# A change to a kernel

A Trainium2 kernel in raw Bass. Each change is traced through the code before it is run; then its result is given, and at the end why.

## The inputs

From the reference program:

~~~python
kernel_name = 'mk_gnn_preln_d4_gnn_r32_c4aa19'
~~~

The reference program's inputs, by name, type and shape:

~~~text
x: float32 [3125, 128]
src: int32 [53125]
dst: int32 [53125]
edge_type_16: int32 [53125]
edge_type_4: int32 [53125]
edge_weight: float32 [53125]
edge_weight1: float32 [53125, 1]
L0_gnn_W_agg: float32 [128, 256]
L0_gnn_b_agg: float32 [128]
L0_gnn_gamma: float32 [128]
L0_gnn_beta: float32 [128]
L1_gnn_W1: float32 [2, 128, 128]
L1_gnn_root1: float32 [128, 128]
L1_gnn_b1: float32 [128]
L1_gnn_W2: float32 [2, 128, 128]
L1_gnn_root2: float32 [128, 128]
L1_gnn_b2: float32 [128]
L2_gnn_Wr1: float32 [4, 128, 64]
L2_gnn_br1: float32 [4, 64]
L2_gnn_Wr2: float32 [4, 64, 64]
L2_gnn_br2: float32 [4, 64]
L2_gnn_Wr3: float32 [4, 64, 128]
L2_gnn_br3: float32 [4, 128]
L2_gnn_Wn1: float32 [640, 64]
L2_gnn_bn1: float32 [64]
L2_gnn_Wn2: float32 [64, 64]
L2_gnn_bn2: float32 [64]
L2_gnn_Wn3: float32 [64, 128]
L2_gnn_bn3: float32 [128]
L3_gnn_W_rel: float32 [3, 16, 128, 128]
L3_gnn_b_rel: float32 [3, 128]
L3_gnn_W_loop: float32 [3, 128, 128]
L3_gnn_W_gat: float32 [3, 128, 128]
L3_gnn_attn_l: float32 [3, 4, 32]
L3_gnn_attn_r: float32 [3, 4, 32]
L3_gnn_b_gat: float32 [3, 128]
L3_gnn_W_fuse: float32 [256, 128]
L3_gnn_b_fuse: float32 [128]
L3_gnn_W_gate: float32 [129, 128]
L3_gnn_b_gate: float32 [128]
~~~

## The kernel

This version passes the check below. Parts that the changes do not touch are left out, as marked.

~~~python
from contextlib import ExitStack
import concourse.bass as bass
from concourse import mybir
P = 128
F32 = mybir.dt.float32
I32 = mybir.dt.int32
ALU = mybir.AluOpType
ACT = mybir.ActivationFunctionType
AX_X = mybir.AxisListType.X
N = 3125
D = 128
E = 53125
NT = 26
NP = NT * P
TPG = 4
GE = TPG * P
# ... lines 17 to 19 left out
WIN = P
RING = 4
TURNS = NG // RING
R4, R16 = 4, 16
H, DH = 4, 32
HID = 64
LAYERS = 3
# ... lines 27 to 29 left out
ROW = 2 * D + H
PARTS = 3
# ... lines 32 to 46 left out
    def sb(self, name, shape, dt=F32):
        return self.stack.enter_context(self.nc.sbuf_tensor(f"{self.name}_{name}", shape, dt))
    def ps(self, name, shape, dt=F32):
# ... lines 50 to 56 left out
class Link:
    def __init__(self, eng, sem, before=0):
        self.eng, self.sem, self.before, self.n = eng, sem, before, 0
# ... lines 60 to 62 left out
    def join(self):
        self.eng.wait_ge(self.sem, self.before + self.n)
# ... lines 65 to 77 left out
def load_phase(nc, n, a):
    with Phase(nc, "load") as ph:
# ... lines 80 to 88 left out
        def bcast(v):
            return v.rearrange("(o d) -> o d", o=1).to_broadcast([P, D])
# ... lines 91 to 115 left out
        for l in range(LAYERS):
            for side, w in enumerate(("L3_gnn_attn_l", "L3_gnn_attn_r")):
                plain.append((n.attn[:, l, side, :], a[w][l].rearrange("h (d o) -> o (h d)", o=1).to_broadcast([P, D])))
# ... lines 119 to 134 left out
        with nc.allow_non_contiguous_dma(reason="bias vectors, one element per partition"), nc.Block() as block:
# ... lines 136 to 149 left out
            def _(dve):
# ... lines 151 to 158 left out
                nc.vector.tensor_copy(n.iota[:, :], iota_i[:, :]).then_inc(made, 1)
                dve.wait_ge(built, 3)
                nc.vector.tensor_copy(n.identb[:, :], n.ident[:, :]).then_inc(made, 1)
            @block.gpsimd
            def _(pool):
                nc.gpsimd.memset(n.ident[:, :], 0.0).then_inc(built, 1)
                nc.gpsimd.iota(iota_i[:, :], pattern=[[1, P]], base=0, channel_multiplier=0).then_inc(built, 1)
# ... lines 166 to 171 left out
                sel = n.selh[:, :].rearrange("q (h d) -> q h d", d=DH)
                for k in range(4):
                    nc.gpsimd.affine_select(out=sel, in_=sel, compare_op=ALU.not_equal, fill=1.0, base=-H * k,
                                            pattern=[[-1, H], [0, DH]], channel_multiplier=1).then_inc(built, 1)
                    nc.gpsimd.affine_select(out=n.gmask[:, :], in_=n.gmask[:, :], compare_op=ALU.not_equal, fill=1.0, base=-k,
                                            pattern=[[-H, RING]], channel_multiplier=1).then_inc(built, 1)
                    pool.wait_ge(built, 2 * k + 7)
            @block.tensor
            def _(pe):
# ... lines 181 to 184 left out
                nc.tensor.matmul(wt[:, 2, :], n.selh[0:H, :], n.selh[0:H, :], start=True, stop=True).then_inc(turned, 1)
def edge_phase(nc, n, flag_table):
    with Phase(nc, "edge") as ph:
        link_sem, ready, turned, taken = ph.sem("link"), ph.sem("ready"), ph.sem("turned"), ph.sem("taken")
# ... lines 189 to 191 left out
        dstl = ph.sb("dstl", [P, GE])
# ... lines 193 to 201 left out
        fields = [f[:, 0, :], idx4[:, :], idx16[:, :], dstl[:, :], n.erow_w[:, 1, :]]
        cols = [n.c_src, n.c_i4, n.c_i16, n.c_dstl, n.c_u]
        with nc.Block() as block:
            @block.vector
            def _(dve):
# ... lines 207 to 209 left out
                link.mark(v.scalar_tensor_tensor(out=idx16[:, :], in0=f[:, 0, :], scalar=float(R16), in1=f[:, 2, :], op0=ALU.mult, op1=ALU.add))
                link.mark(v.scalar_tensor_tensor(out=idx4[:, :], in0=f[:, 0, :], scalar=float(R4), in1=f[:, 3, :], op0=ALU.mult, op1=ALU.add))
                link.mark(v.tensor_copy(ends[:, 0, :], f[:, 1, 0:1].to_broadcast([P, P])))
                link.mark(v.tensor_copy(ends[:, 1, :], f[:, 1, GE - 1:GE].to_broadcast([P, P])))
                link.mark(v.tensor_scalar(ends[:, 2, :], f[:, 1, 0:1].to_broadcast([P, P]), float(NP - WIN), None, ALU.min))
                link.join()
                link.mark(v.tensor_scalar(dstl[:, :], f[:, 1, :], ends[:, 2, 0:1], None, ALU.subtract))
# ... lines 217 to 232 left out
                link.mark(v.tensor_tensor(same[:, 0, 1:GR], fl[:, 0, 1:GR], fl[:, 1, 0:GR - 1], ALU.is_equal))
                link.mark(v.tensor_tensor(same[:, 1, :], fl[:, 0, :], fl[:, 1, :], ALU.is_equal))
# ... lines 235 to 239 left out
                link(v.tensor_scalar(n.seg[:, :, :], n.seg[:, :, :], -1.0, BIG, ALU.add, ALU.mult))
            @block.sync
            def _(sp):
                sp.wait_ge(ready, 1)
                out = flag_table.rearrange("(g h) e -> h g e", h=H)
                for h in range(H):
                    sp.dma_start(out[h, :, 0:GE], rf[:, :]).then_inc(stored, 16)
                    sp.dma_start(out[h, :, GE:2 * GE], rb[:, :]).then_inc(stored, 16)
                sp.wait_ge(stored, 16 * 2 * H)
# ... lines 249 to 259 left out
def norm_steps(nc, ph, link, dve, src, cen, sum_, sq, root, var_ready, root_ready):
# ... lines 261 to 265 left out
    for i, c in enumerate(CH):
        t = slice(c[0], c[0] + c[1])
        mean = sum_[:, 1, t].unsqueeze(2).to_broadcast([P, c[1], D])
        link(v.tensor_tensor(chunk3(cen, c), chunk3(src, c), mean, ALU.subtract))
        link(v.tensor_tensor(sq[:, 0:c[1], :], chunk3(cen, c), chunk3(cen, c), ALU.mult))
        link(v.reduce_sum(sum_[:, 2, t], sq[:, 0:c[1], :], AX_X))
    v.tensor_scalar(sum_[:, 3, :], sum_[:, 2, :], 1.0 / D, EPS, ALU.mult, ALU.add).then_inc(var_ready, 1)
# ... lines 273 to 291 left out
def norm_phase(nc, n, name, table):
    with Phase(nc, name) as ph:
        link_sem, var_ready, root_ready = ph.sem("link"), ph.sem("var"), ph.sem("root")
        h_ready, turned, stored = ph.sem("h_ready"), ph.sem("turned"), ph.sem("stored")
        sum_, root, sq = ph.sb("sum", [P, 4, NT]), ph.sb("rootv", [P, 2, NT]), ph.sb("sq", [P, 4, D])
        ps = ph.ps("ps", [P, NCH, 4, P])
        with nc.Block() as block:
            @block.vector
            def _(dve):
                link = Link(dve, link_sem)
                norm_steps(nc, ph, link, dve, n.x, n.hn, sum_, sq, root, var_ready, root_ready)
                for c in CH:
                    rstd = root[:, 1, c[0]:c[0] + c[1]].unsqueeze(2).to_broadcast([P, c[1], D])
# ... lines 305 to 313 left out
def edge_pass(nc, n, name, table, idx, width, mode):
    regions = {"degree": 2, "spline": 2, "plain": 1}[mode]
    feats = min(width, D)
    with Phase(nc, name) as ph:
# ... lines 318 to 320 left out
        hot = [ph.sem(f"hot{s}") for s in range(RING)]
        used = [ph.sem(f"used{s}") for s in range(RING)]
        added = ph.sem("added")
        cleared, link_sem = ph.sem("cleared"), ph.sem("link")
        idxs = ph.sb("idxs", [P, 2, 2 * TPG], I32)
        g = ph.sb("g", [P, RING, TPG, width])
        oh = ph.sb("oh", [P, RING, TPG, WIN])
        ps = ph.ps("ps", [P, RING, 4 * P])
        if mode == "spline":
            ohw = ph.sb("ohw", [P, RING, TPG, 2, WIN])
        def build_ops():
            return 3 if mode == "spline" else 1
        with nc.Block() as block:
            @block.gpsimd
            def _(pool):
                with pool.Fori(1, TURNS + 1) as turn:
                    for s in range(RING):
                        half, j0 = s // 2, (s % 2) * TPG
                        if s % 2 == 0:
                            pool.wait_ge(used[s], turn)
                            pool.wait_ge(used[s + 1], turn)
                            nc.gpsimd.tensor_copy(idxs[:, half, :], idx[:, bass.ds(turn * (RING * TPG) + (s - RING) * TPG, 2 * TPG)]).then_inc(idx_ready[half], 1)
                            pool.wait_ge(cleared, 1)
                            pool.wait_ge(idx_ready[half], turn)
                        for j in range(TPG):
                            pool.indirect_dma_start(g[:, s, j, :], None, table, bass.IndirectOffsetOnAxis(
                                ap=idxs[:, half, j0 + j:j0 + j + 1], axis=0)).then_inc(got[s], 16)
            @block.tensor
            def _(pe):
                for s in range(RING):
                    pe.sem_inc(used[s], 1)
                with pe.Fori(0, TURNS) as i:
                    for s in range(RING):
                        pe.wait_ge(got[s], i * (16 * TPG) + (got0 + 16 * TPG))
                        pe.wait_ge(hot[s], i * build_ops() + build_ops())
                        pe.wait_ge(added, i * RING + (s + 1))
                        for j in range(TPG):
                            first, last = j == 0, j == TPG - 1
                            if mode == "spline":
                                mm = nc.tensor.matmul(ps[:, s, 0:2 * WIN], g[:, s, j, :], ohw[:, s, j, :, :].rearrange("p a w -> p (a w)"),
                                                      start=first, stop=last)
# ... lines 362 to 365 left out
                            for r, lt in enumerate(left):
                                mm = nc.tensor.matmul(ps[0:feats, s, r * WIN:(r + 1) * WIN], lt, oh[:, s, j, :],
                                                      start=first and r == 0, stop=last, skip_group_check=True)
                        mm.then_inc(used[s], 1)
            @block.vector
            def _(dve):
                v = nc.vector
                v.memset(n.acc[:, 0:regions, :], 0.0).then_inc(cleared, 1)
                dve.wait_ge(cleared, 1)
                dve.sem_inc(added, RING)
                iota = n.iota[:, :].unsqueeze(1).to_broadcast([P, TPG, WIN])
                with dve.Fori(0, TURNS) as i:
                    def build(s):
                        tiles = bass.ds(i * (RING * TPG) + s * TPG, TPG)
                        dstl = n.c_dstl[:, tiles].unsqueeze(2).to_broadcast([P, TPG, WIN])
                        dve.wait_ge(used[s], i + 1)
                        v.tensor_tensor(oh[:, s, :, :], iota, dstl, ALU.is_equal).then_inc(hot[s], 1)
                        if mode == "spline":
                            u = n.c_u[:, tiles].unsqueeze(2).to_broadcast([P, TPG, WIN])
                            dve.wait_ge(hot[s], i * 3 + 1)
                            v.tensor_tensor(ohw[:, s, :, 1, :], oh[:, s, :, :], u, ALU.mult).then_inc(hot[s], 1)
                            dve.wait_ge(hot[s], i * 3 + 2)
                            v.tensor_tensor(ohw[:, s, :, 0, :], oh[:, s, :, :], ohw[:, s, :, 1, :], ALU.subtract).then_inc(hot[s], 1)
                    def add(s):
                        base = nc.vector.value_load(n.base[0:1, bass.ds(i * RING + s, 1)], min_val=0, max_val=NP - WIN)
                        dve.wait_ge(used[s], i + 2)
                        dve.wait_ge(added, i * RING + (RING + s))
                        out = n.acc[0:feats, 0:regions, bass.ds(base, WIN)]
                        v.tensor_tensor(out, out, ps[0:feats, s, 0:regions * WIN].rearrange("p (r w) -> p r w", w=WIN),
                                        ALU.add).then_inc(added, 1)
                    for s in range(RING):
                        build(s)
                        if s:
                            add(s - 1)
                    add(RING - 1)
def mean_layer(nc, n):
    with Phase(nc, "mean") as ph:
        link_sem, var_ready, root_ready = ph.sem("link"), ph.sem("var"), ph.sem("root")
        agg_ready, mixed = ph.sem("agg_ready"), ph.sem("mixed")
        sum_, root, sq = ph.sb("sum", [P, 4, NT]), ph.sb("rootv", [P, 2, NT]), ph.sb("sq", [P, 4, D])
        ps = ph.ps("ps", [P, NCH, 4, P])
        agg, y = n.acc[:, 0, :], n.acc[:, 1, :]
        with nc.Block() as block:
            @block.vector
            def _(dve):
# ... lines 411 to 416 left out
                for q, c in enumerate(CH):
                    dve.wait_ge(mixed, q + 1)
                    b = n.rowb[:, 0, :].unsqueeze(1).to_broadcast([P, c[1], D])
                    link(v.tensor_tensor(chunk3(y, c), ps[:, q, 0:c[1], :], b, ALU.add))
                    link(v.tensor_tensor(chunk3(y, c), chunk3(y, c), chunk3(n.hn, c), ALU.add))
                norm_steps(nc, ph, link, dve, y, y, sum_, sq, root, var_ready, root_ready)
                for c in CH:
                    rstd = root[:, 1, c[0]:c[0] + c[1]].unsqueeze(2).to_broadcast([P, c[1], D])
                    gamma = n.rowb[:, 1, :].unsqueeze(1).to_broadcast([P, c[1], D])
                    beta = n.rowb[:, 2, :].unsqueeze(1).to_broadcast([P, c[1], D])
                    link(v.tensor_tensor(chunk3(y, c), chunk3(y, c), rstd, ALU.mult))
                    link(v.tensor_tensor(chunk3(y, c), chunk3(y, c), gamma, ALU.mult))
                    link(v.tensor_tensor(chunk3(y, c), chunk3(y, c), beta, ALU.add))
                    link(v.scalar_tensor_tensor(out=chunk3(n.x, c), in0=chunk3(y, c), scalar=0.0, in1=chunk3(n.x, c),
                                                op0=ALU.max, op1=ALU.add))
# ... lines 432 to 435 left out
            def _(pe):
                for q, c in enumerate(CH):
                    pe.wait_ge(agg_ready, q + 1)
                    for j in range(c[1]):
                        t = (c[0] + j, 1)
                        nc.tensor.matmul(ps[:, q, j, :], chunk(n.ht, t), n.wagg_t[:, 0, :], start=True, stop=False)
                        mm = nc.tensor.matmul(ps[:, q, j, :], chunk(agg, t), n.wagg_t[:, 1, :], start=False, stop=True)
                    mm.then_inc(mixed, 1)
def spline_layer(nc, n, name, w, bias_row, table):
    with Phase(nc, name) as ph:
        link_sem, agg_ready, mixed = ph.sem("link"), ph.sem("agg_ready"), ph.sem("mixed")
        out_ready, turned, stored = ph.sem("out_ready"), ph.sem("turned"), ph.sem("stored")
        ps = ph.ps("ps", [P, NCH, 4, P])
        a0, a1 = n.acc[:, 0, :], n.acc[:, 1, :]
        with nc.Block() as block:
            @block.vector
            def _(dve):
# ... lines 453 to 457 left out
                for q, c in enumerate(CH):
                    dve.wait_ge(mixed, q + 1)
                    b = n.rowb[:, bias_row, :].unsqueeze(1).to_broadcast([P, c[1], D])
                    ins = v.tensor_tensor(chunk3(n.hn, c), ps[:, q, 0:c[1], :], b, ALU.add)
# ... lines 462 to 465 left out
                    link(v.tensor_tensor(chunk3(n.x, c), chunk3(n.x, c), chunk3(n.hn, c), ALU.add))
            @block.tensor
            def _(pe):
                for q, c in enumerate(CH):
                    pe.wait_ge(agg_ready, 2 * q + 2)
                    for j in range(c[1]):
# ... lines 472 to 474 left out
                        mm = nc.tensor.matmul(ps[:, q, j, :], chunk(n.ht, t), w[:, 2, :], start=False, stop=True)
                    mm.then_inc(mixed, 1)
# ... lines 477 to 494 left out
def message_phase(nc, n, table):
    with Phase(nc, "msg") as ph:
# ... lines 497 to 502 left out
        ps = ph.ps("ps", [P, 8, 4 * P])
        m = n.acc[:, 0:2, :].rearrange("p a (t o) -> p (a t o)", o=2 * D).rearrange("p (t r o) -> p t r o", r=R4, o=HID)
        with nc.Block() as block:
            @block.tensor
            def _(pe):
                for q, c in enumerate(CH):
# ... lines 509 to 521 left out
                    for r in range(R4):
                        pe.wait_ge(kept[2], R4 * q + r + 1)
                        for j in range(c[1]):
                            mm = nc.tensor.matmul(ps[:, R4 + r, j * HID:(j + 1) * HID], a3[:, r, j * P:(j + 1) * P],
                                                  n.wn1[:, 1 + r, :], start=True, stop=True)
                        mm.then_inc(made[3], 1)
# ... lines 528 to 553 left out
def relation_layer(nc, n):
    with Phase(nc, "rel") as ph:
# ... lines 556 to 561 left out
        ps = ph.ps("ps", [P, 3, 2, 4 * P])
        with nc.Block() as block:
            @block.tensor
            def _(pe):
                def first(q):
# ... lines 567 to 569 left out
                first(0)
                for q, c in enumerate(CH):
                    w = c[1] * P
                    if q + 1 < NCH:
                        first(q + 1)
# ... lines 575 to 581 left out
                    for j in range(c[1]):
                        mm = nc.tensor.matmul(ps[:, 2, q % 2, j * D:(j + 1) * D], q2[:, q % 2, j * P:(j + 1) * P], n.wn3[:, :],
                                              start=True, stop=True)
                    mm.then_inc(made[2], 1)
# ... lines 586 to 598 left out
            def _(dve):
                v = nc.vector
                link = Link(dve, link_sem)
                def add_sums(q):
# ... lines 603 to 606 left out
                    v.tensor_tensor(t0[:, q % 2, 0:w], ps[0:HID, 0, q % 2, 0:w], chunk(n.acc[0:HID, 0, :], CH[q]), ALU.add).then_inc(summed, 1)
                add_sums(0)
                for q, c in enumerate(CH):
# ... lines 610 to 612 left out
                    b = n.rowb[:, 5, :].unsqueeze(1).to_broadcast([P, c[1], D])
                    v.tensor_tensor(out[:, 0:c[1], :], ps[:, 2, q % 2, 0:c[1] * D].rearrange("p (t d) -> p t d", d=D), b, ALU.add).then_inc(out_read, 1)
                    dve.wait_ge(out_read, q + 1)
                    link(v.tensor_tensor(chunk3(n.x, c), chunk3(n.x, c), out[:, 0:c[1], :], ALU.add))
def table_phase(nc, n, l, w_rel, table, er_table):
    with Phase(nc, f"tab{l}") as ph:
# ... lines 619 to 626 left out
        zst = ph.sb("zst", [P, 2, D + H])
        prod = ph.sb("prod", [P, 2, D])
        elr = ph.sb("elr", [P, NT, 2 * H])
        rest = ph.sb("rest", [P, NT, H])
        parts = ph.sb("parts", [P, NT, H, PARTS], BF16)
        ps = ph.ps("ps", [P, 3, 1024])
        psz = ph.ps("psz", [P, 2, 512])
        tab = table.rearrange("(t p r) c -> t p r c", p=P, r=R16)
        with nc.Block() as block:
            @block.tensor
            def _(pe):
                pe.wait_ge(loaded, 16)
                for t in range(NT):
                    for half in range(2):
# ... lines 641 to 646 left out
                        for b in range(2):
                            r0 = half * 8 + b * 4
                            mm = nc.tensor.matmul(ps[:, u % 3, b * 512:(b + 1) * 512], chunk(n.ht, (t, 1)),
                                                  wrel[:, r0:r0 + 4, :].rearrange("p r o -> p (r o)"), start=True, stop=True)
                        mm.then_inc(made, 1)
# ... lines 652 to 655 left out
            def _(act):
                for t in range(NT):
# ... lines 658 to 662 left out
                    act.dma_start(tab[t, :, :, D:ROW], zst[:, t % 2, :].unsqueeze(1).to_broadcast([P, R16, ROW - D])).then_inc(stored_z[t % 2], 16)
# ... lines 664 to 666 left out
            def _(dve):
                v = nc.vector
                link = Link(dve, link_sem)
                for t in range(NT):
                    dve.wait_ge(made, 3 * t + 2)
                    if t >= 2:
                        dve.wait_ge(stored_h[t % 2], 16 * (t // 2))
                    v.tensor_copy(st[:, t % 2, 1024:2048], ps[:, (2 * t + 1) % 3, :]).then_inc(took_b, 1)
                    dve.wait_ge(made, 3 * t + 3)
                    if t >= 2:
                        dve.wait_ge(stored_z[t % 2], 16 * (t // 2))
                    v.tensor_copy(zst[:, t % 2, 0:D], psz[:, t % 2, 0:D]).then_inc(took_z, 1)
                    link(v.tensor_tensor(prod[:, :, :], psz[:, t % 2, 0:D].unsqueeze(1).to_broadcast([P, 2, D]), n.attn[:, l, :, :], ALU.mult))
                    v.reduce_sum(elr[:, t, :], prod[:, :, :].rearrange("p s (h d) -> p (s h) d", d=DH), AX_X).then_inc(scores, 1)
                    dve.wait_ge(scores, t + 1)
                    v.tensor_copy(zst[:, t % 2, D:D + H], elr[:, t, 0:H]).then_inc(took_z, 1)
                link(v.tensor_copy(parts[:, :, :, 0], elr[:, :, H:2 * H]))
                link(v.tensor_tensor(rest[:, :, :], elr[:, :, H:2 * H], parts[:, :, :, 0], ALU.subtract))
                link(v.tensor_copy(parts[:, :, :, 1], rest[:, :, :]))
                link(v.tensor_tensor(rest[:, :, :], rest[:, :, :], parts[:, :, :, 1], ALU.subtract))
                v.tensor_copy(parts[:, :, :, 2], rest[:, :, :]).then_inc(scores, 1)
            @block.sync
            def _(sp):
                sp.dma_start(wrel[:, :, :], w_rel[l].rearrange("r c o -> c r o")).then_inc(loaded, 16)
                for t in range(NT):
                    sp.wait_ge(took_a, t + 1)
                    sp.wait_ge(took_b, t + 1)
                    sp.dma_start(tab[t, :, :, 0:D], st[:, t % 2, :].rearrange("p (r o) -> p r o", o=D)).then_inc(stored_h[t % 2], 16)
                sp.wait_ge(scores, NT + 1)
                sp.dma_start(er_table.rearrange("(t p) c -> p t c", p=P), parts[:, :, :, :].rearrange("p t h k -> p t (h k)")).then_inc(stored_e, 16)
                sp.wait_ge(stored_e, 16)
                for k in range(2):
                    sp.wait_ge(stored_h[k], 16 * (NT // 2))
def attend_pass(nc, n, l, table, er_table, flag_table):
    turns = NG // RING
    KC, KA = 12, 2
    with Phase(nc, f"att{l}") as ph:
        got, got0 = n.att_got, n.att_count
        n.att_count += (turns // 2) * 16 * TPG
        landed = [ph.sem(f"landed{p}") for p in range(2)]
        idx_ready = [ph.sem(f"idx_ready{p}") for p in range(2)]
        used = [ph.sem(f"used{k}") for k in range(2 * RING)]
        hot = [ph.sem(f"hot{p}") for p in range(2)]
        er_in = [ph.sem(f"er_in{k}") for k in range(2 * RING)]
        flags_in = [ph.sem(f"flags_in{p}") for p in range(2)]
        half_hot, hot_turned, hot_t = ph.sem("half_hot"), ph.sem("hot_turned"), ph.sem("hot_t")
        er_done, x_ready, x_turned, cut = ph.sem("er_done"), ph.sem("x_ready"), ph.sem("x_turned"), ph.sem("cut")
        ends_ready, grown, back, spread = ph.sem("ends_ready"), ph.sem("grown"), ph.sem("back"), ph.sem("spread")
        parted = ph.sem("parted")
        gap, fac_ready, scaled, added = ph.sem("gap"), ph.sem("fac_ready"), ph.sem("scaled"), ph.sem("added")
        cleared, link_c, link_a = ph.sem("cleared"), ph.sem("link_c"), ph.sem("link_a")
        idxs = ph.sb("idxs", [P, 2, RING * TPG], I32)
        g = ph.sb("g", [P, 2 * RING, TPG, ROW])
        oh = ph.sb("oh", [P, 2 * RING, TPG, WIN])
        ohb = ph.sb("ohb", [P, 2 * RING, TPG, WIN], BF16)
        oht = ph.sb("oht", [P, RING, TPG, P], BF16)
        erw = ph.sb("erw", [P, 2 * RING, H * PARTS], BF16)
        flags = ph.sb("flags", [RING * H, 2, 2, GE])
        er = ph.sb("er", [P, RING * TPG, H])
        x = ph.sb("x_v", [P, TPG, RING, H])
        fwd = ph.sb("fwd", [RING * H, GE])
        bwd = ph.sb("bwd", [RING * H, GE])
        ex = ph.sb("ex_v", [RING * H, GE])
        ends = ph.sb("ends_v", [RING * H, 2, RING])
        run = ph.sb("run", [P, RING + 1])
        cin = ph.sb("cin", [P, RING])
        top = ph.sb("top", [P, RING])
        diff = ph.sb("diff", [P, 2, 2, RING])
# ... lines 735 to 741 stand in the diff
        ps_x = ph.ps("ps_x", [P, GE])
        ps_w = ph.ps("ps_w", [P, 512])
        ps_t = [ps_two[:, k, 0:TPG * P // 2].bitcast(BF16).rearrange("p (t e) -> p t e", e=P) for k in range(2)]
        er_ps = ps_two[:, 1, 256:256 + RING * TPG * H * PARTS]
        ex_ps = ps_w[:, 0:TPG * RING * H].rearrange("p (k g h) -> p k g h", k=TPG, h=H)
# ... lines 747 to 752 stand in the diff
                step(i, 1, False, False)
                step(i + 1, 0, False, False)
            step(turns // 2 - 1, 1, False, True)
            finish(turns // 2 - 1, 1)
        with nc.Block() as block:
            @block.gpsimd
            def _(pool):
                with pool.Fori(1, turns // 2 + 1) as lap:
                    for p in range(2):
                        pool.wait_ge(landed[p], lap)
                        nc.gpsimd.tensor_copy(idxs[:, p, :], n.c_i16[:, bass.ds(lap * (2 * RING * TPG) + (p - 2) * RING * TPG, RING * TPG)]).then_inc(idx_ready[p], 1)
                        for s in range(RING):
                            k = RING * p + s
                            pool.wait_ge(cleared, 1)
                            if s == 0:
                                pool.wait_ge(idx_ready[p], lap)
                            pool.wait_ge(used[k], lap)
                            for j in range(TPG):
                                pool.indirect_dma_start(g[:, k, j, :], None, table, bass.IndirectOffsetOnAxis(
                                    ap=idxs[:, p, s * TPG + j:s * TPG + j + 1], axis=0)).then_inc(got[k], 16)
            @block.sync
            def _(sp):
                with sp.Fori(0, turns // 2) as i:
                    for p in range(2):
                        sp.wait_ge(cut, i * 2 + (p + 1))
                        sp.dma_start(flags[:, p, :, :].rearrange("q a e -> q (a e)"),
                                     flag_table[bass.ds(i * (2 * RING * H) + p * RING * H, RING * H), :]).then_inc(flags_in[p], 16)
                        for s in range(RING):
                            k = RING * p + s
                            base = sp.value_load(n.base[0:1, bass.ds(i * (2 * RING) + k, 1)], min_val=0, max_val=NP - WIN)
                            sp.wait_ge(er_done, i * 8 + (4 * p + s + 1))
                            sp.dma_start(erw[:, k, :], er_table[bass.ds(base, WIN), :]).then_inc(er_in[k], 16)
            @block.tensor
            def _(pe):
                def multiply(i, p, s):
                    k = RING * p + s
# ... lines 789 to 815 stand in the diff
                            mm = nc.tensor.matmul(er_ps[:, q:q + H * PARTS], oht[:, s, j, :], erw[:, RING * p + s, :], start=True, stop=True)
                        mm.then_inc(er_done, 1)
                def step(i, p, first, last):
                    pe.wait_ge(x_ready, i * 2 + (p + 2))
                    pe.wait_ge(cut, i * 2 + (p + 2))
                    for j in range(TPG):
# ... lines 822 to 828 stand in the diff
                    pe.wait_ge(fac_ready, i * 2 + (p + 1))
                    nc.tensor.matmul(end_ps, n.selh[:, :], ends[:, :, :].rearrange("q a g -> q (a g)"), start=True, stop=True)
# ... lines 831 to 848 stand in the diff
                    def keep_turned(s):
                        c = 4 * p + s
                        act.wait_ge(hot_turned, i * 8 + (c + 1))
                        act.wait_ge(er_done, i * 8 + (c + 1 + RING))
                        nc.scalar.copy(oht[:, s, :, :], ps_t[s % 2][:, :, :]).then_inc(hot_t, 1)
                    for s in range(RING):
                        act.wait_ge(hot[p], i * RING + (s + 1))
                        nc.scalar.copy(ohb[:, RING * p + s, :, :], oh[:, RING * p + s, :, :]).then_inc(half_hot, 1)
                        if s:
                            keep_turned(s - 1)
                    keep_turned(RING - 1)
                def step(i, p, first, last):
# ... lines 861 to 867 stand in the diff
                    if not last:
                        look_up(*after(i, p))
                act.sem_inc(hot_t, 2)
                act.sem_inc(spread, 1)
                act.sem_inc(fac_ready, 1)
                look_up(0, 0)
                steps(act, step, lambda i, p: None)
            @block.vector
# ... lines 876 to 887 stand in the diff
                    base = v.value_load(n.base[0:1, bass.ds(i * (2 * RING) + k, 1)], min_val=0, max_val=NP - WIN)
                    if s == 0:
                        dve.wait_ge(fac_ready, i * 2 + (p + 2))
                    dve.wait_ge(used[k], i + 2)
                    dve.wait_ge(added, i * 8 + (4 * p + s + RING))
                    new = ps[:, s, 0:3 * WIN].rearrange("p (r w) -> p r w", w=WIN)
                    old = n.acc[:, 1:3, bass.ds(base, 1)]
                    link.mark(v.tensor_scalar(new[:, 1:3, 0:1], new[:, 1:3, 0:1], fac[:, p, 1, s:s + 1], None, ALU.mult))
                    link.mark(v.tensor_scalar(old, old, fac[:, p, 0, s:s + 1], None, ALU.mult))
                    link.join()
                    link.check(KA)
                    out = n.acc[:, :, bass.ds(base, WIN)]
                    v.tensor_tensor(out, out, new, ALU.add).then_inc(added, 1)
                def scale(i, p, s):
                    w = exc[:, :, s, :].unsqueeze(3).to_broadcast([P, TPG, H, DH])
                    v.tensor_tensor(zs[:, s, :, :].rearrange("p t (h d) -> p t h d", d=DH),
                                    g[:, RING * p + s, :, D:2 * D].rearrange("p t (h d) -> p t h d", d=DH), w, ALU.mult).then_inc(scaled, 1)
                def step(i, p, first, last):
                    link = Link(dve, link_c, i * (2 * KC) + p * KC)
                    groups = bass.ds(i * (2 * RING) + p * RING, RING)
                    for s in range(RING):
                        dve.wait_ge(got[RING * p + s], i * (16 * TPG) + (got0 + 16 * TPG))
                    dve.wait_ge(er_done, i * 8 + (4 * p + 3 * RING))
                    dve.wait_ge(x_turned, i * 2 + (p + 1))
                    link(v.reduce_sum(er[:, :, :].rearrange("p t h -> p (t h)"), er_ps.rearrange("p (c k) -> p c k", k=PARTS), AX_X))
                    el = g[:, RING * p:RING * (p + 1), :, 2 * D:ROW]
                    link(v.tensor_tensor(x[:, :, :, :].rearrange("p t s h -> p s t h"), el, er[:, :, :].rearrange("p (s t) h -> p s t h", t=TPG), ALU.add))
# ... lines 915 to 920 stand in the diff
                    link(v.tensor_tensor_scan(fwd[:, :], flags[:, p, 0, :], line, -BIG, ALU.add, ALU.max))
                    link(v.tensor_tensor_scan(bwd[:, ::-1], flags[:, p, 1, ::-1], fwd[:, ::-1], -BIG, ALU.add, ALU.max))
                    dve.wait_ge(back, i * 2 + (p + 1))
                    v.tensor_tensor(ex[:, :], line, bwd[:, :], ALU.subtract).then_inc(cut, 1)
# ... lines 925 to 942 stand in the diff
                    link(v.tensor_tensor(top[:, :], cin[:, :], end_ps[:, 0:RING], ALU.max))
                    link.mark(v.tensor_copy(run[:, 0:1], run[:, RING:RING + 1]))
                    v.tensor_tensor(diff[:, p, 0, :], cin[:, :], top[:, :], ALU.subtract).then_inc(gap, 1)
                    v.tensor_tensor(diff[:, p, 1, :], end_ps[:, 0:RING], top[:, :], ALU.subtract).then_inc(gap, 1)
# ... lines 947 to 968 stand in the diff
        fused, hc_ready, gated, sig, h_ready = ph.sem("fused"), ph.sem("hc"), ph.sem("gated"), ph.sem("sig"), ph.sem("h_ready")
        turned, x_ready, stored, bias_ready, rel_read = ph.sem("turned"), ph.sem("x_ready"), ph.sem("stored"), ph.sem("bias"), ph.sem("rel_read")
        den_made, den_read = ph.sem("den_made"), ph.sem("den_read")
        gbias = ph.sb("gbias", [P, 1])
        rel = ph.sb("rel", [P, 2, 4 * P])
        hc = ph.sb("hc_v", [P, 2, 4 * P])
        gate = ph.sb("gate", [P, 2, 4 * P])
        ps = ph.ps("ps", [P, 4, 2, 4 * P])
        a0, a1, a2 = (n.acc[:, k, :] for k in range(3))
        gating, last = l == 0, l == LAYERS - 1
        with nc.Block() as block:
            @block.vector
            def _(dve):
                v = nc.vector
                link = Link(dve, link_sem)
                link(v.tensor_tensor(gbias[:, :], n.cols[:, 8:9], n.tw[:, :], ALU.mult))
                v.tensor_tensor(gbias[:, :], gbias[:, :], n.cols[:, 7:8], ALU.add).then_inc(bias_ready, 1)
                for q, c in enumerate(CH):
                    w = c[1] * P
                    dve.wait_ge(den_made, q + 1)
                    v.tensor_scalar(chunk(a2, c), ps[:, 3, q % 2, 0:w], 1e-30, None, ALU.max).then_inc(den_read, 1)
                    dve.wait_ge(den_read, q + 1)
                    link(v.reciprocal(chunk(a2, c), chunk(a2, c)))
                    link(v.tensor_tensor(chunk(a1, c), chunk(a1, c), chunk(a2, c), ALU.mult))
                    v.tensor_scalar(chunk(a1, c), chunk(a1, c), n.cols[:, 3 + l:4 + l], None, ALU.add).then_inc(gat_ready, 1)
                    dve.wait_ge(rel_made, q + 1)
                    if q >= 2:
                        dve.wait_ge(fused, q - 1)
                    v.scalar_tensor_tensor(out=rel[:, q % 2, 0:w], in0=ps[:, 0, q % 2, 0:w], scalar=n.cols[:, l:l + 1],
                                           in1=chunk(a0, c), op0=ALU.add, op1=ALU.add).then_inc(rel_ready, 1)
                    if gating:
                        dve.wait_ge(sig, q + 1)
                        link(v.tensor_tensor(gate[:, q % 2, 0:w], gate[:, q % 2, 0:w], hc[:, q % 2, 0:w], ALU.mult))
                        v.tensor_scalar(chunk(n.ht, c), gate[:, q % 2, 0:w], 0.0, None, ALU.max).then_inc(h_ready, 1)
                    if last:
                        dve.wait_ge(turned, q + 1)
                        v.tensor_tensor(chunk3(n.x, c), chunk3(n.x, c), ps[:, 2, q % 2, 0:w].rearrange("p (t d) -> p t d", d=D),
                                        ALU.add).then_inc(x_ready, 1)
            @block.tensor
            def _(pe):
                for q, c in enumerate(CH):
                    w = c[1] * P
                    if q >= 2:
                        pe.wait_ge(rel_ready, q - 1)
                    if q >= 2:
                        pe.wait_ge(den_read, q - 1)
                    nc.tensor.matmul(ps[:, 3, q % 2, 0:w], n.same_head[:, :], chunk(a2, c), start=True, stop=True).then_inc(den_made, 1)
                    nc.tensor.matmul(ps[:, 0, q % 2, 0:w], n.wloop[:, l, :], chunk(n.ht, c), start=True, stop=True).then_inc(rel_made, 1)
                    pe.wait_ge(rel_ready, q + 1)
                    pe.wait_ge(gat_ready, q + 1)
                    if q >= 2:
                        pe.wait_ge(hc_ready, q - 1)
                    nc.tensor.matmul(ps[:, 1, q % 2, 0:w], n.wfuse[:, 0, :], rel[:, q % 2, 0:w], start=True, stop=False)
                    nc.tensor.matmul(ps[:, 1, q % 2, 0:w], n.wfuse[:, 1, :], chunk(a1, c), start=False, stop=True).then_inc(fused, 1)
                    pe.wait_ge(hc_ready, q + 1)
                    if gating:
                        if q >= 2:
                            pe.wait_ge(sig, q - 1)
                        nc.tensor.matmul(ps[:, 2, q % 2, 0:w], n.wgate[:, :], hc[:, q % 2, 0:w], start=True, stop=True).then_inc(gated, 1)
                    if last:
                        if q >= 2:
                            pe.wait_ge(x_ready, q - 1)
                        for j in range(c[1]):
# ... lines 1032 to 1047 left out
            if last:
                @block.sync
                def _(sp):
                    n_dma = 0
                    for q, c in enumerate(CH):
                        sp.wait_ge(x_ready, q + 1)
# ... lines 1054 to 1061 left out
def kernel_body(nc, a, out):
# ... lines 1063 to 1066 left out
    er_table = nc.dram_tensor("er_table", (NP, H * PARTS), BF16).ap()
    flag_table = nc.dram_tensor("flag_table", (GR * H, 2 * GE), F32).ap()
# ... lines 1069 to 1071 left out
    with ExitStack() as whole, ExitStack() as early:
        def sb(name, shape, dt=F32, ctx=whole):
            return ctx.enter_context(nc.sbuf_tensor(name, shape, dt))
        n.ident, n.iota, n.ones = sb("ident", [P, P]), sb("iota", [P, P]), sb("ones", [P, P])
        n.identb, n.selh, n.gmask = sb("identb", [P, P], BF16), sb("selh", [RING * H, P]), sb("gmask", [RING * H, RING])
# ... lines 1077 to 1080 left out
        n.c_i16, n.c_dstl = sb("c_i16", [P, TILES], I32), sb("c_dstl", [P, TILES])
# ... lines 1082 to 1137 left out
~~~

## The check

Each version is built for the chip and then run in the instruction-level simulator with its race detector on. The run must end, and the outputs must be finite and agree with the reference within bounds. A version can fail by a data race, a semaphore race, a deadlock, NaN or inf, wrong values, a read of memory that it has not written, or a refusal by the build. The simulator fills memory that was never written with NaN and refuses most reads of bytes that still belong to an earlier tile. The race detector takes semaphore waits and drains, with what follows from them, as order. Queue order serves between TensorE's matmuls and transposes, except in the row-tile case below; on another engine it does not order a compute instruction's write after an earlier compute instruction's read, whatever the distance. It also counts as data races, when nothing orders them, two engines on one PSUM bank and 32-partition quadrant, reads included; two matmuls from different row tiles of one tiling mode into one bank and quadrant; and two Pool instructions in which different Q7 cores both read or both write the same 16 partitions, the cores being counted from each operand's start partition. A wait on an engine's compute instruction covers its earlier compute instructions. Most reads of SBUF or PSUM bytes last written under another tensor's name are refused, padding included.

## Change 1, to the kernel above

~~~diff
--- before.py
+++ after.py
@@ -735,7 +735,7 @@
         fac = ph.sb("fac", [P, 2, 2, RING])
         exc = ph.sb("exc", [P, TPG, RING, H])
         exr = ph.sb("exr", [P, RING, TPG, H])
-        exd = ph.sb("exd", [P, RING, TPG, H, DH], BF16)
+        exd = ph.sb("exd", [P, 2, RING, TPG, H, DH], BF16)
         zs = ph.sb("zs", [P, RING, TPG, D])
         ps = ph.ps("ps", [P, RING, 4 * P])
         ps_two = ph.ps("ps_two", [P, 2, 512])
@@ -747,6 +747,8 @@
         end_ps = ps_x[:, 0:2 * RING]
         def after(i, p):
             return (i, 1) if p == 0 else (i + 1, 0)
+        def before(i, p):
+            return (i, 0) if p else (i - 1, 1)
         def steps(eng, step, finish):
             step(0, 0, True, False)
             with eng.Fori(0, turns // 2 - 1) as i:
@@ -789,27 +791,25 @@
                     pe.wait_ge(hot[p], i * RING + (s + 1))
                     pe.wait_ge(got[k], i * (16 * TPG) + (got0 + 16 * TPG))
                     pe.wait_ge(scaled, i * 8 + (4 * p + s + 1))
-                    if s == 0:
-                        pe.wait_ge(parted, i * 2 + (p + 2))
+                    pe.wait_ge(parted, i * 2 + (p + 1))
                     pe.wait_ge(added, i * 8 + (4 * p + s + 1))
                     for j in range(TPG):
                         nc.tensor.matmul(ps[:, s, 0:WIN], g[:, k, j, 0:D], oh[:, k, j, :], start=j == 0, stop=j == TPG - 1, skip_group_check=True)
                         nc.tensor.matmul(ps[:, s, WIN:2 * WIN], zs[:, s, j, :], oh[:, k, j, :], start=False, stop=j == TPG - 1, skip_group_check=True)
-                        mm = nc.tensor.matmul(ps[:, s, 2 * WIN:3 * WIN], exd[:, s, j, :, :].rearrange("p h d -> p (h d)"), ohb[:, k, j, :],
+                        mm = nc.tensor.matmul(ps[:, s, 2 * WIN:3 * WIN], exd[:, p, s, j, :, :].rearrange("p h d -> p (h d)"), ohb[:, k, j, :],
                                               start=False, stop=j == TPG - 1, skip_group_check=True)
                     mm.then_inc(used[k], 1)
+                def turn_hot(i, p, s):
+                    c = 4 * p + s
+                    pe.wait_ge(half_hot, i * 8 + (c + 1))
+                    pe.wait_ge(hot_t, i * 8 + (c + 1))
+                    pe.wait_ge(x_ready, i * 2 + (p + 1))
+                    for j in range(TPG):
+                        t = nc.tensor.transpose(ps_t[s % 2][:, j, :], ohb[:, RING * p + s, j, :], n.identb[:, :])
+                    t.then_inc(hot_turned, 1)
                 def look_up(i, p):
+                    pe.wait_ge(hot_t, i * 8 + (4 * p + 6))
                     for s in range(RING):
-                        c = 4 * p + s
-                        pe.wait_ge(half_hot, i * 8 + (c + 1))
-                        pe.wait_ge(hot_t, i * 8 + (c + 1))
-                        for j in range(TPG):
-                            t = nc.tensor.transpose(ps_t[s % 2][:, j, :], ohb[:, RING * p + s, j, :], n.identb[:, :])
-                        t.then_inc(hot_turned, 1)
-                    for s in range(RING):
-                        if s == 0:
-                            pe.wait_ge(hot_t, i * 8 + (4 * p + 6))
-                            pe.wait_ge(x_ready, i * 2 + (p + 1))
                         pe.wait_ge(er_in[RING * p + s], i * 16 + 16)
                         for j in range(TPG):
                             q = (s * TPG + j) * H * PARTS
@@ -822,7 +822,7 @@
                         t = nc.tensor.transpose(ps_x[0:RING * H, j * P:(j + 1) * P], x[:, j, :, :].rearrange("p s h -> p (s h)"), n.ident[:, :])
                     t.then_inc(x_turned, 1)
                     if not first:
-                        multiply(*((i, 0) if p else (i - 1, 1)), RING - 1)
+                        multiply(*before(i, p), 2)
                     pe.wait_ge(grown, i * 2 + (p + 1))
                     pe.wait_ge(ends_ready, i * 4 + (2 * p + 2))
                     pe.wait_ge(spread, i * 2 + (p + 1))
@@ -831,18 +831,28 @@
                     for j in range(TPG):
                         t = nc.tensor.transpose(ex_ps[:, j, :, :], ex[:, j * P:(j + 1) * P], n.ident[0:RING * H, 0:RING * H])
                     t.then_inc(back, 1)
+                    if not first:
+                        multiply(*before(i, p), 3)
                     multiply(i, p, 0)
                     if not last:
+                        turn_hot(*after(i, p), 0)
+                    multiply(i, p, 1)
+                    if not last:
+                        for s in range(1, RING):
+                            turn_hot(*after(i, p), s)
                         look_up(*after(i, p))
-                    multiply(i, p, 1)
+                def finish(i, p):
                     multiply(i, p, 2)
+                    multiply(i, p, 3)
                 for k in range(2 * RING):
                     pe.sem_inc(used[k], 1)
                 pe.sem_inc(er_done, 2 * RING)
                 pe.sem_inc(x_turned, 1)
                 pe.sem_inc(back, 1)
+                for s in range(RING):
+                    turn_hot(0, 0, s)
                 look_up(0, 0)
-                steps(pe, step, lambda i, p: multiply(i, p, RING - 1))
+                steps(pe, step, finish)
             @block.scalar
             def _(act):
                 def look_up(i, p):
@@ -861,7 +871,7 @@
                     act.wait_ge(cut, i * 2 + (p + 3))
                     nc.scalar.activation(ex[:, :], ex[:, :], ACT.Exp).then_inc(grown, 1)
                     act.wait_ge(back, i * 2 + (p + 2))
-                    act.wait_ge(parted, i * 2 + (p + 1))
+                    act.wait_ge(scaled, i * 8 + (4 * p + 4))
                     nc.scalar.copy(exc[:, :, :, :], ex_ps).then_inc(spread, 1)
                     act.wait_ge(gap, i * 4 + (2 * p + 2))
                     nc.scalar.activation(fac[:, p, :, :], diff[:, p, :, :], ACT.Exp).then_inc(fac_ready, 1)
@@ -876,12 +886,11 @@
             def _(dve):
                 v = nc.vector
                 iota = n.iota[:, :].unsqueeze(1).to_broadcast([P, TPG, WIN])
-                def build(i, p):
-                    for s in range(RING):
-                        k = RING * p + s
-                        dstl = n.c_dstl[:, bass.ds(i * (2 * RING * TPG) + k * TPG, TPG)].unsqueeze(2).to_broadcast([P, TPG, WIN])
-                        dve.wait_ge(used[k], i + 1)
-                        v.tensor_tensor(oh[:, k, :, :], iota, dstl, ALU.is_equal).then_inc(hot[p], 1)
+                def build(i, p, s):
+                    k = RING * p + s
+                    dstl = n.c_dstl[:, bass.ds(i * (2 * RING * TPG) + k * TPG, TPG)].unsqueeze(2).to_broadcast([P, TPG, WIN])
+                    dve.wait_ge(used[k], i + 1)
+                    v.tensor_tensor(oh[:, k, :, :], iota, dstl, ALU.is_equal).then_inc(hot[p], 1)
                 def add(i, p, s):
                     link = Link(dve, link_a, i * (8 * KA) + (4 * p + s) * KA)
                     k = RING * p + s
@@ -915,6 +924,8 @@
                     xf = x[:, :, :, :].rearrange("p t s h -> p (t s h)")
                     dve.sem_inc(landed[p], 1)
                     v.scalar_tensor_tensor(out=xf, in0=xf, scalar=0.2, in1=xf, op0=ALU.mult, op1=ALU.max).then_inc(x_ready, 1)
+                    if not first:
+                        add(*before(i, p), 1)
                     dve.wait_ge(x_turned, i * 2 + (p + 2))
                     dve.wait_ge(flags_in[p], i * 16 + 16)
                     line = ps_x[0:RING * H, :]
@@ -925,18 +936,17 @@
                     v.tensor_scalar(ends[:, 0, :], n.gmask[:, :], bwd[:, 0:1], None, ALU.mult).then_inc(ends_ready, 1)
                     v.tensor_scalar(ends[:, 1, :], n.gmask[:, :], fwd[:, GE - 1:GE], None, ALU.mult).then_inc(ends_ready, 1)
                     if not first:
-                        add(*((i, 0) if p else (i - 1, 1)), RING - 1)
+                        add(*before(i, p), 2)
                     dve.wait_ge(spread, i * 2 + (p + 2))
                     scale(i, p, 0)
                     w = exc[:, :, :, :].rearrange("p t s h -> p s t h")
-                    link(v.tensor_copy(exd[:, :, :, :, 0], w))
-                    link(v.tensor_tensor(exr[:, :, :, :], w, exd[:, :, :, :, 0], ALU.subtract))
-                    link(v.tensor_copy(exd[:, :, :, :, 1], exr[:, :, :, :]))
-                    link(v.tensor_tensor(exr[:, :, :, :], exr[:, :, :, :], exd[:, :, :, :, 1], ALU.subtract))
-                    for s in range(1, RING):
-                        scale(i, p, s)
-                    dve.wait_ge(scaled, i * 8 + (4 * p + 4))
-                    v.tensor_copy(exd[:, :, :, :, 2], exr[:, :, :, :]).then_inc(parted, 1)
+                    part = exd[:, p, :, :, :, :]
+                    link(v.tensor_copy(part[:, :, :, :, 0], w))
+                    link(v.tensor_tensor(exr[:, :, :, :], w, part[:, :, :, :, 0], ALU.subtract))
+                    link(v.tensor_copy(part[:, :, :, :, 1], exr[:, :, :, :]))
+                    link(v.tensor_tensor(exr[:, :, :, :], exr[:, :, :, :], part[:, :, :, :, 1], ALU.subtract))
+                    v.tensor_copy(part[:, :, :, :, 2], exr[:, :, :, :]).then_inc(parted, 1)
+                    scale(i, p, 1)
                     dve.wait_ge(back, i * 2 + (p + 2))
                     link(v.tensor_tensor_scan(run[:, 1:RING + 1], n.seg[:, 1, groups], end_ps[:, RING:2 * RING], run[:, 0:1], ALU.add, ALU.max))
                     link(v.tensor_tensor(cin[:, :], run[:, 0:RING], n.seg[:, 0, groups], ALU.add))
@@ -947,22 +957,34 @@
                     link.join()
                     dve.wait_ge(gap, i * 4 + (2 * p + 2))
                     link.check(KC)
+                    dve.wait_ge(parted, i * 2 + (p + 1))
                     if not last:
-                        build(*after(i, p))
-                    for s in range(RING - 1):
+                        build(*after(i, p), 0)
+                    scale(i, p, 2)
+                    if not last:
+                        build(*after(i, p), 1)
+                    if not first:
+                        add(*before(i, p), 3)
+                    scale(i, p, 3)
+                    if not last:
+                        build(*after(i, p), 2)
+                        build(*after(i, p), 3)
+                    add(i, p, 0)
+                def finish(i, p):
+                    for s in range(1, RING):
                         add(i, p, s)
                 v.memset(n.acc[:, :, :], 0.0).then_inc(cleared, 1)
                 v.memset(run[:, :], -BIG).then_inc(cleared, 1)
-                v.memset(exd[:, :, :, :, :], 0.0).then_inc(cleared, 1)
+                v.memset(exd[:, :, :, :, :, :], 0.0).then_inc(cleared, 1)
                 dve.wait_ge(cleared, 3)
                 for p in range(2):
                     dve.sem_inc(landed[p], 1)
                 dve.sem_inc(x_ready, 1)
                 dve.sem_inc(cut, 2)
-                dve.sem_inc(parted, 1)
                 dve.sem_inc(added, RING)
-                build(0, 0)
-                steps(dve, step, lambda i, p: add(i, p, RING - 1))
+                for s in range(RING):
+                    build(0, 0, s)
+                steps(dve, step, finish)
 def fuse_phase(nc, n, l, out):
     with Phase(nc, f"fuse{l}") as ph:
         link_sem, gat_ready, rel_made, rel_ready = ph.sem("link"), ph.sem("gat"), ph.sem("rel_made"), ph.sem("rel")
~~~

### Trace

1. The diff, hunk by hunk.
- `exd` gains a dimension of 2; it holds two step parities in BF16.
- `before(i, p)` is added and names the preceding step.
- PE `multiply`: the `parted` wait applies to every `s` with threshold `i * 2 + (p + 1)`, and the matmul reads `exd[:, p, s, ...]`. `turn_hot` is split out of `look_up`, which touches `ps_t` and semaphores `half_hot`, `hot_t`, `x_ready`, `hot_turned`.
- PE `step`: the multiplies move by one or two places, and `finish` now runs multiplies 2 and 3. The prologue turns four groups before `look_up(0, 0)`.
- ACT `step`: the wait before the write of `exc` changes from `parted` to `scaled`.
- DVE: `build` takes one `s`; `add`, `scale` and `build` interleave; the `exd` writes go to `part`; the initial `sem_inc(parted, 1)` is gone; `finish` adds 1 to 3.

2. Space and operands. `exd` per partition was 4*4*4*32*2 = 4096 bytes and becomes 8192, a growth of 4 KiB. The SBUF total cannot be formed from the printed lines. `part[:, :, :, :, 0]` has the same free shape 4, 4, 4 as `w`, and the stationary operand still flattens h and d to 128 contiguous elements. Elements d = 3 to 31 are zeroed by the enlarged memset, covered by `dve.wait_ge(cleared, 3)`.

3. Could the transposes of `turn_hot` meet the read of `er_ps`? `ps_t[1]` takes words 0 to 255 of `ps_two[:, 1]`, and `er_ps` takes 256 to 447 of the same 2 KiB bank. DVE reads `er_ps` before it raises `x_ready` in each step. For step (0, 1), `turn_hot` waits for `x_ready` >= 2; the initial value is 1 and step (0, 0) makes it 2. Since the `er` reduction precedes that increment through `link`, the bank is free. ACT's reads of `ps_t[1]` end at `hot_t` = 2 + 8i + 4p + 4, exactly the threshold `i * 8 + (4 * p + 6)` ahead of the `er` matmuls.

4. Is `ps_t` reused safely between its own groups? Group c waits for `hot_t` >= 8i + c + 1. Starting at 2, the copy of group c - 2 brings it to 8i + c + 1. The same parity's earlier copy is therefore covered, across steps as well.

5. Is `zs` overwritten while PE reads it? `scale(i, p, 0)` follows the previous step's `add(..., 0)`, which waits for `used`. `scale` 1 follows `add(before, 1)`, `scale` 2 follows `add(before, 2)`, and `scale` 3 follows `add(before, 3)`. Each add's `used[k]` >= i + 2 says that the matmuls on that slot are complete.

6. The `parted` counts. With no initial increment, step (0, 0) makes 1 and PE asks for 1; step (0, 1) makes 2 and PE asks for 2; step (5, 0) makes 11 and PE asks for 11. These agree. The DVE wait before `build` asks for the same values. The number of `link` calls is unchanged at this place, four before and four after, so `link.check(KC)` sees no new count.

7. The changed ACT wait. The lines are, in order: `act.wait_ge(cut, i * 2 + (p + 3))`, the Exp, `act.wait_ge(back, i * 2 + (p + 2))`, `act.wait_ge(scaled, i * 8 + (4 * p + 4))`, then the copy into `exc` with `.then_inc(spread, 1)`. The purpose would be to protect `exc` from an overwrite while an earlier `scale` reads it. Which step's scales does the threshold name?
 `scaled` is incremented only in `scale`, once per call. The initial increments printed are: PE on `used`, `er_done`, `x_turned`, `back`; ACT on `hot_t`, `spread`, `fac_ready`; DVE on `landed`, `x_ready`, `cut`, `added`. None is on `scaled`, so it starts at 0. PE's own threshold in `multiply`, `i * 8 + (4 * p + s + 1)`, fits that start.
 After `scale(i, p, 3)` the value is 8i + 4p + 4. The previous step's last scale leaves 8i + 4p. The ACT threshold therefore names the current step's fourth scale.

8. Step (0, 0) by hand. `cut` starts at 2 and DVE's `ex` subtraction makes it 3, so the Exp can run. `back` starts at 1 and PE's transposes of `ex` make it 2. ACT then waits for `scaled` >= 4 with `scaled` = 0.
 On DVE, `first` is true, so no adds run. It reaches `dve.wait_ge(spread, i * 2 + (p + 2))`, that is 2. `spread` is 1 from `act.sem_inc(spread, 1)`. The second increment belongs to the `exc` copy, behind ACT's wait. `scale(0, 0, 0)` stands after DVE's wait in program order, as do the other three.

9. Can any other path release either wait? GpSimd and SP increment neither semaphore in their printed blocks. PE only waits on both: it passes the `back` increment and stops in `multiply(0, 0, 0)` at `scaled` >= 1. The loop is not involved: the cycle is in the unconditional `step(0, 0, True, False)`. The old wait was different, since `parted` >= 1 was met by the removed initial increment.

10. A middle or last step gives the same relation. At (5, 1) ACT asks for 48, which only `scale(5, 1, 3)` gives, while that scale needs `spread` = 13 from the same ACT copy. The error is thus one whole step in every trip.

11. Could a race come first? Before the stop, PE, ACT and DVE run no further than step (0, 0)'s head, with fresh `zs`, `exc` and `exd`; the bank sharing was closed in step 3, and the builds each wait for `used`. Nothing unordered appears there.

12. Weighing. The certain fault is the ACT and DVE cycle in the first attention step: ACT waits for four scales, and DVE waits for the copy that feeds them. It does not depend on any schedule. The space growth stays an unproved doubt. The forecast is a deadlock, found by the simulator stopping.

Verdict before the run: it deadlocks (chance of passing: 2 in 100).

### Result

The version deadlocked.

~~~text
DeadlockException: Deadlock detected!
simulate(): machine quiescent with 21 timeline(s) still parked — deadlock:
  core 0 I-13003: parked on SemWait { wait: SyncWait { sync_type: semaphore, id: 140, ant_name: Some("att0_cut"), wait_mode: sem_ge_reg, wait_value: None, wait_reg: Some("SP_tmp_4781") }, receive_overhead_ns: 0 }
  core 0 I-4556: parked on SemWait { wait: SyncWait { sync_type: semaphore, id: 114, ant_name: Some("att0_used0"), wait_mode: sem_ge_reg, wait_value: None, wait_reg: Some("Pool_Pool___fori_4537_i_snap_4540") }, receive_overhead_ns: 8 }
  core 0 I-4958: parked on SemWait { wait: SyncWait { sync_type: semaphore, id: 148, ant_name: Some("att0_scaled"), wait_mode: sem_ge_imm, wait_value: Some(1), wait_reg: None }, receive_overhead_ns: 12 }
  core 0 I-5532: parked on SemWait { wait: SyncWait { sync_type: semaphore, id: 148, ant_name: Some("att0_scaled"), wait_mode: sem_ge_imm, wait_value: Some(4), wait_reg: None }, receive_overhead_ns: 8 }
  core 0 I-5723: parked on SemWait { wait: SyncWait { sync_type: semaphore, id: 144, ant_name: Some("att0_spread"), wait_mode: sem_ge_imm, wait_value: Some(2), wait_reg: None }, receive_overhead_ns: 7 }
[cut]
~~~

## Trying a fix

Steps 7 and 8 found it. I-5532, parked on `att0_scaled` for 4, is ACT's wait before the `exc` copy; I-5723, on `att0_spread` for 2, is DVE's wait before `scale(0, 0, 0)`; I-4958 is PE's wait for 1. The printed message is cut. The threshold must name the previous step's scales.

~~~diff
--- before.py
+++ after.py
@@ -872,5 +872,5 @@
                     nc.scalar.activation(ex[:, :], ex[:, :], ACT.Exp).then_inc(grown, 1)
                     act.wait_ge(back, i * 2 + (p + 2))
-                    act.wait_ge(scaled, i * 8 + (4 * p + 4))
+                    act.wait_ge(scaled, i * 8 + (4 * p))
                     nc.scalar.copy(exc[:, :, :, :], ex_ps).then_inc(spread, 1)
                     act.wait_ge(gap, i * 4 + (2 * p + 2))
~~~

ACT now asks for 0 in step (0, 0), 4 in (0, 1) and 8 in (1, 0). Each count ends with the previous `scale(..., 3)`, which follows the `part` instructions that read `exc`, so the overwrite stays protected. The next increment of `scaled` needs this copy's `spread`. The reordered multiplies, builds and adds show no second cycle when followed by hand. Left-out lines and a race hidden by the early stop remain the risk. Chance of passing: 89 in 100.

The patched version passed the check.

The patched version passed, so the cycle is gone and no second fault showed in the check; it was not run on a chip. The patch cures the fault, adds no unneeded order and gives up no part of the change. "Each count ends with the previous `scale(..., 3)`" is false for the count 0 in step (0, 0), which has no previous scale and needs none. The printed lines show no other place to mend.

## Why change 1 failed

The deciding rule comes from the code and the message: a threshold must be reachable from increments that do not depend on anything behind the wait. Increments that rest on the waiter's earlier instructions are allowed: the patched threshold of 4 in step (0, 1) is met by scales that needed ACT's copy of step (0, 0). Before the change the `parted` threshold named the preceding step's last part, which DVE made only after all four of that step's scales, so it protected `exc` from an early overwrite. The Trainium skill's page on debugging hangs lists unsatisfiable semaphore waits as a cause, so a chip would hang too (not run).

The trace in hindsight. Steps 7 and 8 decided it, and both hold: the threshold on `scaled` names the current step's fourth scale, and that scale waits for ACT's own copy. The values 48 and 13 at (5, 1) in step 10 hold too.

The doubt over the 4 KiB growth of `exd` in step 2 rested on left-out lines. The patched version keeps the same `exd` and passed, so it is settled for the check. That pass also agrees with the closures of steps 3 to 6.

To carry over. When a change moves a buffer's overwrite wait to another semaphore, compute its threshold for the first step from the printed initial increments, and check that it names the previous readers and not readers that depend on the overwrite itself.
